# A change to a kernel

A Trainium2 kernel in Tile for eight cores. Each change is traced through the code before it is run; then its result is given, and at the end why.

## The inputs

From the reference program:

~~~python
kernel_name = 'mk_seq_postln_d1_jaxref_r4_cd425a'
~~~

The reference program's inputs, by name, type and shape, before any split over the cores:

~~~text
L0_attn_x: bfloat16 [8, 512, 256]
L0_attn_ln_w: bfloat16 [2, 256]
L0_attn_ln_b: bfloat16 [2, 256]
L0_attn_in_proj_w: bfloat16 [2, 1160, 256]
L0_attn_conv_w: bfloat16 [2, 640, 4]
L0_attn_conv_b: bfloat16 [2, 640]
L0_attn_dt_bias: bfloat16 [2, 8]
L0_attn_A_log: bfloat16 [2, 8]
L0_attn_D: bfloat16 [2, 8]
L0_attn_rms_w: bfloat16 [2, 512]
L0_attn_out_proj_w: bfloat16 [2, 256, 512]
L0_ffn_gate_w: bfloat16 [256, 8]
L0_ffn_gate_b: bfloat16 [8]
L0_ffn_w1: bfloat16 [8, 256, 2048]
L0_ffn_b1: bfloat16 [8, 2048]
L0_ffn_w2: bfloat16 [8, 1024, 256]
L0_ffn_b2: bfloat16 [8, 256]
~~~

## The kernel

This version passes the check below.

~~~python
import concourse.bass as bass
from concourse import mybir
from concourse import replica_groups as rg
F32 = mybir.dt.float32
F16 = mybir.dt.float16
BF16 = mybir.dt.bfloat16
ALU = mybir.AluOpType
ACT = mybir.ActivationFunctionType
EPS = 1e-5
CAP = 192
PRIO = 400
def input_shard_spec():
    return {"L0_attn_x": (("core_a", "core_b", "hbm"), None, None)}
def kernel(tc, ins, outs):
    nc = tc.nc
    V, S, G, T = nc.vector, nc.scalar, nc.gpsimd, nc.tensor
    out = outs[0]
    P = 128
    x_d = ins["L0_attn_x"]
    from contextlib import ExitStack
    with ExitStack() as es:
        cst = es.enter_context(tc.sbuf_pool(name="cst", bufs=1))
        sm = es.enter_context(tc.sbuf_pool(name="sm", bufs=2))
        aes = ExitStack()
        aw = aes.enter_context(tc.sbuf_pool(name="aw", bufs=1))
        wp = aes.enter_context(tc.sbuf_pool(name="wp", bufs=1))
        wk2 = aes.enter_context(tc.sbuf_pool(name="wk2", bufs=2))
        wk4 = aes.enter_context(tc.sbuf_pool(name="wk4", bufs=4))
        wk3 = aes.enter_context(tc.sbuf_pool(name="wk3", bufs=3))
        psM = aes.enter_context(tc.psum_pool(name="psM", bufs=2))
        psE = aes.enter_context(tc.psum_pool(name="psE", bufs=2))
        psS = aes.enter_context(tc.psum_pool(name="psS", bufs=1))
        xb = cst.tile([P, 4, 256], BF16, name="xb")
        nc.sync.dma_start(xb[:], x_d[0].rearrange("(c p) d -> p c d", p=P))
        wn, wdt, won = [], [], []
        rows = aw.tile([26, P], BF16, name="rows")
        cwr = aw.tile([10, 512], BF16, name="cwr")
        dtbr = aw.tile([1, 16], BF16, name="dtbr")
        AD = aw.tile([P, 2, 16], BF16, name="AD")
        def load_w(l):
            w_d = ins["L0_attn_in_proj_w"]
            wn.append(wp.tile([P, 9, 256], BF16, name=f"wn{l}"))
            wdt.append(wp.tile([8, 256], BF16, name=f"wdt{l}"))
            won.append(wp.tile([P, 2, 512], BF16, name=f"won{l}"))
            nc.sync.dma_start(wn[l][:, 4:9, :], w_d[l, 512:1152, :].rearrange("(j p) d -> p j d", p=P))
            nc.sync.dma_start(wdt[l][:], w_d[l, 1152:1160, :])
            nc.sync.dma_start(wn[l][:, 0:4, :], w_d[l, 0:512, :].rearrange("(j p) d -> p j d", p=P))
            nc.sync.dma_start(won[l][:], ins["L0_attn_out_proj_w"][l].rearrange("(j p) d -> p j d", p=P))
        nc.scalar.dma_start(rows[10:14, :], ins["L0_attn_ln_w"][:, :].rearrange("l (j p) -> (l j) p", p=P))
        nc.scalar.dma_start(rows[14:18, :], ins["L0_attn_ln_b"][:, :].rearrange("l (j p) -> (l j) p", p=P))
        nc.scalar.dma_start(rows[0:10, :], ins["L0_attn_conv_b"][:, :].rearrange("l (j p) -> (l j) p", p=P))
        nc.scalar.dma_start(rows[18:26, :], ins["L0_attn_rms_w"][:, :].rearrange("l (j p) -> (l j) p", p=P))
        nc.gpsimd.dma_start(cwr[:], ins["L0_attn_conv_w"][:, :, :].rearrange("l (j p) k -> (l j) (p k)", p=P))
        load_w(0)
        nc.gpsimd.dma_start(dtbr[:], ins["L0_attn_dt_bias"][:, :].rearrange("(o l) h -> o (l h)", o=1))
        nc.gpsimd.dma_start(AD[:, 0, :], ins["L0_attn_A_log"][:, :].flatten().partition_broadcast(P))
        nc.gpsimd.dma_start(AD[:, 1, :], ins["L0_attn_D"][:, :].flatten().partition_broadcast(P))
        load_w(1)
        gwb = cst.tile([P, 2, 8], BF16, name="gwb")
        nc.sync.dma_start(gwb[:], ins["L0_ffn_gate_w"][:, :].rearrange("(k p) e -> p k e", p=P))
        gbb = cst.tile([1, 8], BF16, name="gbb")
        nc.sync.dma_start(gbb[:], ins["L0_ffn_gate_b"][:].rearrange("(o e) -> o e", o=1))
        b1b = cst.tile([P, P], BF16, name="b1b")
        nc.sync.dma_start(b1b[:], ins["L0_ffn_b1"][:, :].rearrange("e (j p) -> (e j) p", p=P))
        b2b = cst.tile([8, 256], BF16, name="b2b")
        nc.sync.dma_start(b2b[:], ins["L0_ffn_b2"][:, :])
        w1s, w2s = [], []
        def load_expert(e, pool):
            w = pool.tile([P, 2, 2048], BF16, name=f"w1_{e}")
            nc.sync.dma_start(w[:], ins["L0_ffn_w1"][e].rearrange("(k p) f -> p k f", p=P))
            w1s.append(w)
            w = pool.tile([P, 8, 256], BF16, name=f"w2_{e}")
            nc.sync.dma_start(w[:], ins["L0_ffn_w2"][e].rearrange("(k p) f -> p k f", p=P))
            w2s.append(w)
        for e in range(6):
            load_expert(e, cst)
        nc.scalar.preload_act_table_set("natural_log_exp_and_others")
        wz = cst.tile([P, 256], F16, name="wz")
        V.memset(wz[:], 1.0)
        ones = cst.tile([P, P], F16, name="ones")
        V.memset(ones[:], 1.0)
        nhalf = cst.tile([P, 4], F32, name="nhalf")
        V.memset(nhalf[:], -0.5)
        epsT = cst.tile([P, 1], F32, name="epsT")
        V.memset(epsT[:], EPS)
        def sel(nm, op, pat, base, cm, dt=F16):
            t = cst.tile([P, P], dt, name=nm)
            G.affine_select(out=t[:], in_=ones[:], pattern=pat, compare_op=op, fill=0.0, base=base, channel_multiplier=cm)
            return t
        identb = sel("identb", ALU.is_equal, [[-1, P]], 0, 1, BF16)
        ident = sel("ident", ALU.is_equal, [[-1, P]], 0, 1)
        tri_inc = sel("tri_inc", ALU.is_ge, [[1, P]], 0, -1)
        tri_gt = sel("tri_gt", ALU.is_gt, [[-1, P]], 0, 1)
        tri_lt = sel("tri_lt", ALU.is_gt, [[1, P]], 0, -1)
        iotai = cst.tile([P, CAP], mybir.dt.int32, name="iotai")
        G.iota(iotai[:], pattern=[[1, CAP]], base=1, channel_multiplier=0)
        iota = cst.tile([P, CAP], F16, name="iota")
        G.tensor_copy(iota[:], iotai[:])
        gw = cst.tile([P, 2, 8], F16, name="gw")
        G.tensor_copy(gw[:], gwb[:])
        b1 = cst.tile([P, 8, 16], F32, name="b1")
        b2 = cst.tile([8, 256], F16, name="b2")
        G.tensor_copy(b2[:], b2b[:])
        vec = aw.tile([P, 26], F32, name="vec")
        cwf = aw.tile([P, 4, 10], F32, name="cwf")
        Aneg = aw.tile([P, 16], F32, name="Aneg")
        Dp = aw.tile([P, 2, 4], F32, name="Dp")
        BTs = []
        for i in range(2):
            t = aw.tile([P, 256], F16, name=f"BT{i}")
            V.memset(t[64:128, :], 0.0)
            BTs.append(t)
        pres = []
        for l in range(2):
            t = aw.tile([P, 5, 516], F16, name=f"pre{l}")
            V.memset(t[:, :, 0:4], 0.0)
            pres.append(t)
        WT = [aw.tile([P, 2, 1160], F16, name=f"WT{l}") for l in range(2)]
        WoT = [aw.tile([P, 4, 256], F16, name=f"WoT{l}") for l in range(2)]
        dconv = [aw.tile([P, 5, 4, P], F16, name=f"dconv{l}") for l in range(2)]
        dD = [aw.tile([P, 4, P], F16, name=f"dD{l}") for l in range(2)]
        def warm(ps, n, rhs=None):
            for _ in range(n):
                T.matmul(ps[:, 256:512], wz[:, 0:128], wz[:] if rhs is None else rhs, start=False, stop=True, skip_group_check=True)
        def prep_vec():
            ps = psM.tile([P, 26], BF16, name="mm", tag="mm")
            T.transpose(ps[:], rows[:], identb[0:26, 0:26])
            V.tensor_copy(vec[:], ps[:])
        def prep_cw():
            ps = psM.tile([P, 4, 10], BF16, name="mm", tag="mm")
            for k in range(4):
                T.transpose(ps[:, k, :], cwr[:].rearrange("r (p k) -> r k p", k=4)[:, k, :], identb[0:10, 0:10])
            V.tensor_copy(cwf[:], ps[:])
        def prep_b1():
            ps = psM.tile([P, P], BF16, name="mm", tag="mm")
            T.transpose(ps[:], b1b[:], identb[:])
            V.tensor_copy(b1[:].rearrange("p e j -> p (e j)"), ps[:])
        def prep_AD():
            S.activation(Aneg[:], AD[:, 0, :], ACT.Exp)
            G.tensor_scalar(Aneg[:], Aneg[:], -1.0, None, ALU.mult)
            for l in range(2):
                for hh in range(2):
                    G.tensor_copy(Dp[64 * hh:64 * hh + 64, l, :], AD[64 * hh:64 * hh + 64, 1, :].rearrange("p (l q two) -> p l q two", l=2, two=2)[:, l, :, hh])
        def prep_xbc(l):
            for k in range(2):
                ps = psM.tile([P, 5, P], BF16, name="mm", tag="mm")
                for j in range(5):
                    T.transpose(ps[:, j, :], wn[l][:, 4 + j, k * P:(k + 1) * P], identb[:])
                S.copy(WT[l][:, k, 512:1152], ps[:].rearrange("p a b -> p (a b)"))
            ps = psM.tile([P, 2, 8], BF16, name="mm", tag="mm")
            for k in range(2):
                T.transpose(ps[:, k, :], wdt[l][:, k * P:(k + 1) * P], identb[0:8, 0:8])
            S.copy(WT[l][:, :, 1152:1160], ps[:])
        def prep_z(l):
            for k in range(2):
                ps = psM.tile([P, 4, P], BF16, name="mm", tag="mm")
                for j in range(4):
                    T.transpose(ps[:, j, :], wn[l][:, j, k * P:(k + 1) * P], identb[:])
                S.copy(WT[l][:, k, 0:512], ps[:].rearrange("p a b -> p (a b)"))
        def prep_o(l):
            ps = psM.tile([P, 4, 256], BF16, name="mm", tag="mm")
            for j in range(4):
                for m in range(2):
                    T.transpose(ps[:, j, m * P:(m + 1) * P], won[l][:, m, j * P:(j + 1) * P], identb[:])
            for j in range(4):
                V.tensor_scalar(WoT[l][:, j, :], ps[:, j, :], vec[:, 18 + 4 * l + j:19 + 4 * l + j], None, ALU.mult)
        def prep_dconv(l, eng):
            for j in (4, 0, 1, 2, 3):
                for k in range(4):
                    eng.tensor_scalar(dconv[l][:, j, k, :], ident[:], cwf[:, k, 5 * l + j:5 * l + j + 1], None, ALU.mult)
        def prep_dD(l, eng):
            for j in range(4):
                eng.tensor_scalar(dD[l][:, j, :], ident[:], Dp[:, l, j:j + 1], None, ALU.mult)
        x1T = cst.tile([P, 2, 512], F16, name="x1T")
        hn = [cst.tile([P, 4, 256], F32, name=f"hn{l}") for l in range(2)]
        hx = cst.tile([P, 4, 256], F32, name="hx")
        hs = [xb, hn[0]]
        res = [xb, hx]
        x1h = cst.tile([P, 4, 256], F16, name="x1h")
        Ps0 = cst.tile([P, 4, 2 * CAP], F16, name="Ps0")
        xg0 = cst.tile([P, 2, 2 * CAP], F16, name="xg0")
        gmv = cst.tile([P, 4, 2], F32, name="gmv")
        grs = cst.tile([P, 4], F32, name="grs")
        lg = cst.tile([P, 4, 8], F32, name="lg")
        m8 = cst.tile([P, 4, 8], F32, name="m8")
        mk = cst.tile([P, 4, 8], F16, name="mk")
        posm = cst.tile([P, 4, 8], F32, name="posm")
        st = {}
        def ln2(src, c0, dst, tag, pool):
            bs = sm.tile([P, 2, 6], F32, name="bs" + tag)
            mv = sm.tile([P, 2, 2], F32, name="mv" + tag)
            rs = sm.tile([P, 2], F32, name="rs" + tag)
            for c in range(2):
                V.bn_stats(bs[:, c, :], src[:, c0 + c, :])
                V.bn_aggr(mv[:, c, :], bs[:, c, :])
            if pool:
                V.tensor_scalar(rs[:], mv[:, :, 1], EPS, None, ALU.add)
                G.tensor_tensor(rs[:], rs[:], nhalf[:, 0:2], ALU.pow)
            else:
                S.activation(rs[:], mv[:, :, 1], ACT.Ln, bias=epsT[:])
                S.activation(rs[:], rs[:], ACT.Exp, scale=-0.5)
            for c in range(2):
                V.tensor_scalar(dst(c), src[:, c0 + c, :], mv[:, c, 0:1], rs[:, c:c + 1], ALU.subtract, ALU.mult)
        def A_steps(l, g):
            D = st[(l, g)] = {}
            c0 = 2 * g
            def a0():
                u = D["u"] = wk2.tile([P, 2, 256], F16, name="u")
                ln2(hs[l], c0, lambda c: u[:, c, :], "a", (l, g) == (1, 1))
            def a1():
                uT = D["uT"] = wk2.tile([P, 2, 256], F16, name="uT")
                pst = psM.tile([P, 4, 2, P], F16, name="mm", tag="mm")
                ps = pst[:, 0:2]
                if (l, g) != (0, 0):
                    for k in range(6):
                        T.transpose(pst[:, 3, 1, :], ident[:], ident[:])
                if (l, g) == (1, 1):
                    for k in range(12):
                        T.transpose(pst[:, 3, 1, :], st[(1, 0)]["E"][:, 1, 0, :], ident[:])
                for k in range(2):
                    for c in range(2):
                        T.transpose(ps[:, k, c, :], D["u"][:, c, k * P:(k + 1) * P], ident[:])
                for k in range(2):
                    w, b = vec[:, 10 + 2 * l + k:11 + 2 * l + k], vec[:, 14 + 2 * l + k:15 + 2 * l + k]
                    if (k == 0 and (l, g) != (1, 0)) or (l, g) == (1, 1):
                        V.tensor_scalar(uT[:, k, :], ps[:, k].rearrange("p c t -> p (c t)"), w, b, ALU.mult, ALU.add)
                    else:
                        S.activation(uT[:, k, :], ps[:, k].rearrange("p c t -> p (c t)"), ACT.Identity, bias=b, scale=w)
            def a2():
                pst = psS.tile([P, 512], F32, name="sm", tag="sm")
                ps = pst[:, 0:16].rearrange("p (c h) -> p c h", c=2)
                for c in range(2):
                    T.matmul(ps[:, c, :], ones[0:1, :], dtbr[:, 8 * l:8 * l + 8], start=(c == 0), stop=False, skip_group_check=True)
                    for k in range(2):
                        T.matmul(ps[:, c, :], D["uT"][:, k, c * P:(c + 1) * P], WT[l][:, k, 1152:1160], start=False, stop=(k == 1), skip_group_check=True)
                D["pdt"] = ps
            def a2s():
                ps = D["pdt"]
                ab = sm.tile([P, 2, 8], F32, name="ab")
                S.activation(ab[:], ps, ACT.Abs)
                S.activation(ab[:], ab[:], ACT.Exp, scale=-1.0)
                S.activation(ab[:], ab[:], ACT.Ln, bias=1.0)
                dt = D["dt"] = wk2.tile([P, 2, 8], F32, name="dt")
                V.scalar_tensor_tensor(dt[:], ps, 0.0, ab[:], ALU.max, ALU.add)
                dA = sm.tile([P, 2, 8], F32, name="dA")
                V.tensor_tensor(dA[:], dt[:], Aneg[:, 8 * l:8 * l + 8].unsqueeze(1).broadcast_to([P, 2, 8]), ALU.mult)
                dAh = D["dAh"] = wk2.tile([P, 2, 8], F16, name="dAh")
                V.tensor_scalar(dAh[:], dA[:], -30000.0, None, ALU.max)
                Wt = D["Wt"] = [wk3.tile([P, 8, P], F16, name="Wt") for _ in range(2)]
                for c in range(2):
                    for eng, o in ((V, slice(0, 4)), (G, slice(4, 8))):
                        eng.tensor_tensor(Wt[c][:, o], tri_inc[:].unsqueeze(1).broadcast_to([P, 4, P]),
                                          dAh[:, c, o].unsqueeze(2).broadcast_to([P, 4, P]), ALU.mult)
            def a3(js):
                def f():
                    ps = psM.tile([P, 2, 256], F32, name="mm", tag="mm")
                    n = len(js)
                    for i, j in enumerate(js):
                        for k in range(2):
                            T.matmul(ps[:, i, :], WT[l][:, k, 512 + j * P:512 + (j + 1) * P], D["uT"][:, k, :], start=(i == 0 and k == 0), stop=(k == 1), skip_group_check=True)
                    (S.copy if (js[0] == 0 and (l, g) != (1, 1)) or (l, g) == (1, 0) else V.tensor_copy)(pres[l][:, js[0]:js[0] + n, 4 + 256 * g:260 + 256 * g], ps[:, 0:n, :])
                return f
            def a4():
                ps = psS.tile([P, 2, 8], F32, name="sm", tag="sm")
                T.matmul(ps[:].rearrange("p c h -> p (c h)"), tri_gt[:], D["dAh"][:].rearrange("p c h -> p (c h)"), start=True, stop=True)
                de = D["de"] = wk2.tile([P, 2, 8], F16, name="de")
                S.activation(de[:], ps[:], ACT.Exp)
                D["L"] = [wk4.tile([P, 8, P], F16, name="L") for _ in range(2)]
                D["E"] = wk2.tile([P, 2, 4, P], F16, name="E")
                D["El"] = wk2.tile([P, 2, 4, 1], F32, name="El")
            def a5(c, q):
                def f():
                    ps = psE.tile([P, 4, P], F32, name="pe", tag="pe")
                    T.matmul(ps[:], tri_gt[:], D["Wt"][c][:, 4 * q:4 * q + 4, :], start=True, stop=True)
                    S.activation(D["L"][c][:, 4 * q:4 * q + 4, :], ps[:], ACT.Exp)
                return f
            def a5e(c):
                def f():
                    ps = psE.tile([P, 4, P], F32, name="pe", tag="pe")
                    for hh in range(2):
                        T.matmul(ps[64 * hh:64 * hh + 64], ones[:, 0:64], D["Wt"][c][:].rearrange("p (q two) t -> p q two t", two=2)[:, :, hh, :], start=True, stop=True, skip_group_check=True)
                    S.activation(D["E"][:, c], ps[:], ACT.Exp)
                    S.activation(D["El"][:, c], ps[:, :, P - 1:P], ACT.Exp)
                return f
            def a6(js):
                def f():
                    if js[0] == 4:
                        D["xT"] = wk2.tile([P, 4, 256], F16, name="xT")
                        D["CC"] = wk2.tile([P, 256], F16, name="CC")
                        D["BT"] = BTs[g]
                    ps = psM.tile([P, 2, 256], F32, name="mm", tag="mm")
                    for i, j in enumerate(js):
                        for k in range(4):
                            T.matmul(ps[:, i, :], dconv[l][:, j, k, :], pres[l][:, j, 256 * g + 1 + k:256 * g + 257 + k], start=(i == 0 and k == 0), stop=(k == 3), skip_group_check=True)
                    for i, j in enumerate(js):
                        cb = vec[:, 5 * l + j:5 * l + j + 1]
                        if j < 4:
                            S.activation(D["xT"][:, j, :], ps[:, i, :], ACT.Silu, bias=cb)
                        else:
                            S.activation(D["BT"][0:64, :], ps[0:64, i, :], ACT.Silu, bias=cb[0:64])
                            S.activation(D["CC"][64:128, :], ps[64:128, i, :], ACT.Silu, bias=cb[64:128])
                            V.tensor_copy(D["CC"][0:64, :], D["CC"][64:128, :])
                return f
            def a7(jp):
                def f():
                    if jp == 0:
                        D["zs"] = wk2.tile([P, 4, 256], F16, name="zs")
                    ps = psM.tile([P, 2, 256], F32, name="mm", tag="mm")
                    for i in range(2):
                        j = 2 * jp + i
                        for k in range(2):
                            T.matmul(ps[:, i, :], WT[l][:, k, j * P:(j + 1) * P], D["uT"][:, k, :], start=(i == 0 and k == 0), stop=(k == 1), skip_group_check=True)
                    S.activation(D["zs"][:, 2 * jp:2 * jp + 2, :], ps[:], ACT.Silu)
                return f
            def hp(f):
                def g():
                    with tc.high_priority(offset=PRIO):
                        f()
                return g
            H = dict(ln=hp(a0), uT=hp(a1), dt=hp(a2), sp=hp(a2s), p4=a3((4,)), p01=a3((0, 1)), p23=a3((2, 3)), de=a4)
            C = dict(L=[a5(0, 0), a5(0, 1), a5(1, 0), a5(1, 1)], E=[a5e(0), a5e(1)], bc=a6((4,)), x=[a6((0, 1)), a6((2, 3))], z=[a7(0), a7(1)])
            return H, C
        def B_pre(l, g):
            D = st[(l, g)]
            def p0():
                px = psS.tile([P, 2, 4, P], F16, name="px", tag="px")
                for cc in range(2):
                    for j in range(4):
                        T.transpose(px[:, cc, j, :], D["xT"][:, j, cc * P:cc * P + P], ident[:])
                pb = psS.tile([P, 2, P], F16, name="pbt", tag="sm")
                for cc in range(2):
                    T.transpose(pb[:, cc, :], D["BT"][:, cc * P:cc * P + P], ident[:])
                xdt = D["xdt"] = wk2.tile([P, 2, 8, 64], F16, name="xdt")
                Bt = D["Bt"] = wk2.tile([P, 2, 64], F16, name="Bt")
                S.copy(Bt[:], pb[:, :, 0:64])
                D["xdd"] = []
                for cc in range(2):
                    V.tensor_tensor(xdt[:, cc], px[:, cc].rearrange("p a (b q) -> p (a b) q", q=64),
                                    D["dt"][:, cc, :].unsqueeze(2).broadcast_to([P, 8, 64]), ALU.mult)
                    if 2 * g + cc < 3:
                        xdd = wk2.tile([P, 8, 64], F16, name="xdd")
                        G.tensor_tensor(xdd[:], xdt[:, cc], D["de"][:, cc, :].unsqueeze(2).broadcast_to([P, 8, 64]), ALU.mult)
                        D["xdd"].append(xdd)
            def p1():
                pg = psS.tile([P, 2, P], F32, name="pg", tag="pb")
                for cc in range(2):
                    T.matmul(pg[:, cc, :], D["BT"][:, cc * P:cc * P + P], D["CC"][:, cc * P:cc * P + P], start=(cc == 0), stop=True, skip_group_check=True)
                Gm = wk2.tile([P, 2, P], F16, name="Gm")
                V.tensor_tensor(Gm[:], pg[:], tri_inc[:].unsqueeze(1).broadcast_to([P, 2, P]), ALU.mult)
                D["M"] = []
                for cc in range(2):
                    M = wk2.tile([P, 8, P], F16, name="M")
                    V.tensor_tensor(M[:], D["L"][cc][:], Gm[:, cc, :].unsqueeze(1).broadcast_to([P, 8, P]), ALU.mult)
                    D["M"].append(M)
                    if 2 * g + cc > 0:
                        (G if (l, g) == (1, 1) else V).tensor_tensor(D["E"][:, cc], D["E"][:, cc], D["CC"][:, cc * P:cc * P + P].unsqueeze(1).broadcast_to([P, 4, P]), ALU.mult)
            return [p0, p1]
        def B_steps(l, g, cc):
            D = st[(l, g)]
            c = 2 * g + cc
            cs = slice(cc * P, cc * P + P)
            R = {}
            def b2():
                py = R["py"] = (psE.tile([P, 4, P], F32, name="pe", tag="pe") if (g, cc) == (1, 1) else psS.tile([P, 4, P], F32, name="py", tag="py"))
                for q in range(4):
                    T.matmul(py[:, q, :], dD[l][:, q, :], D["xT"][:, q, cs], start=(q == 0), stop=False, skip_group_check=True)
                if c > 0:
                    S0 = st[(l, "S")]
                    for h in range(8):
                        o = slice((h % 2) * 64, (h % 2) * 64 + 64)
                        T.matmul(py[o, h // 2, :], S0[o, h // 2, :], D["E"][o, cc, h // 2, :], start=False, stop=False, skip_group_check=True)
            def b3():
                py = R["py"]
                for h in range(8):
                    o = (h % 2) * 64
                    T.matmul(py[o:o + 64, h // 2, :], D["xdt"][:, cc, h, :], D["M"][cc][:, h, :], start=False, stop=True, skip_group_check=True)
                if cc == 0:
                    D["yz"] = wk2.tile([P, 4, 256], F16, name="yz")
                if c < 3:
                    pS = psS.tile([P, 4, 64], F32, name="pb", tag="pb")
                    for hh in range(2):
                        T.matmul(pS[64 * hh:64 * hh + 64], D["Bt"][:, cc, :], D["xdd"][cc][:].rearrange("p (q two) x -> p q two x", two=2)[:, :, hh, :], start=True, stop=True, skip_group_check=True)
                    Sn = wk2.tile([P, 4, 64], F16, name="Sn")
                    if c == 0:
                        V.tensor_copy(Sn[:], pS[:])
                    else:
                        tmp = wk2.tile([P, 4, 64], F32, name="tmp")
                        (G if l == 1 else V).tensor_tensor(tmp[:], st[(l, "S")][:], D["El"][:, cc].broadcast_to([P, 4, 64]), ALU.mult)
                        V.tensor_tensor(Sn[:], pS[:], tmp[:], ALU.add)
                    st[(l, "S")] = Sn
                V.tensor_tensor(D["yz"][:, :, cs], py[:], D["zs"][:, :, cs], ALU.mult)
                sq = R["sq"] = wk2.tile([P, 4, P], BF16, name="sq")
                if (l, g) == (1, 1):
                    S.activation(sq[:], D["yz"][:, :, cs], ACT.Square)
                else:
                    V.tensor_tensor(sq[:], D["yz"][:, :, cs], D["yz"][:, :, cs], ALU.mult)
            def b4():
                pqt = psS.tile([P, 512], F32, name="sm", tag="sm")
                pq = pqt[:, 0:1]
                if l == 1 or c == 3:
                    warm(pqt, 4)
                for j in range(4):
                    T.matmul(pq, R["sq"][:, j, :], ones[:, 0:1], start=(j == 0), stop=(j == 3), skip_group_check=True)
                rr = sm.tile([P, 1], F32, name="rr")
                V.tensor_scalar(rr[:], pq, 1.0 / 512.0, EPS, ALU.mult, ALU.add)
                G.tensor_tensor(rr[:], rr[:], nhalf[:, 0:1], ALU.pow)
                po = psS.tile([P, 256], F32, name="pb", tag="pb")
                for j in range(4):
                    T.matmul(po[:], D["yz"][:, j, cs], WoT[l][:, j, :], start=(j == 0), stop=(j == 3))
                V.scalar_tensor_tensor(hn[l][:, c, :], po[:], rr[:], res[l][:, c, :], ALU.mult, ALU.add)
                if l == 0:
                    G.tensor_tensor(hx[:, c, :], hn[0][:, c, :], xb[:, c, :], ALU.add)
            return [b2, b3, b4]
        def G_steps(c):
            ya = hn[1][:, c, :]
            def g0():
                bs = sm.tile([P, 6], F32, name="gbs")
                V.bn_stats(bs[:], ya)
                V.bn_aggr(gmv[:, c, :], bs[:])
                S.activation(grs[:, c:c + 1], gmv[:, c, 1:2], ACT.Ln, bias=epsT[:])
                S.activation(grs[:, c:c + 1], grs[:, c:c + 1], ACT.Exp, scale=-0.5)
                V.tensor_scalar(x1h[:, c, :], ya, gmv[:, c, 0:1], grs[:, c:c + 1], ALU.subtract, ALU.mult)
            def g1():
                ps = psE.tile([P, 8, P], F16, name="pe", tag="pe")
                for k in range(6):
                    T.transpose(ps[:, 7, :], ident[:], ident[:])
                for k in range(2):
                    T.transpose(ps[:, k, :], x1h[:, c, k * P:(k + 1) * P], ident[:])
                (S.copy if c > 1 else V.tensor_copy)(x1T[:, :, c * P:(c + 1) * P], ps[:, 0:2, :])
                pgt = psM.tile([P, 512], F32, name="mm", tag="mm")
                pg = pgt[:, 0:8]
                T.matmul(pg, ones[0:1, :], gbb[:], start=True, stop=False, skip_group_check=True)
                warm(pgt, 3)
                for k in range(2):
                    T.matmul(pg, x1T[:, k, c * P:(c + 1) * P], gw[:, k, :], start=False, stop=(k == 1), skip_group_check=True)
                st[("pg", c)] = pg
            def g2():
                pg = st[("pg", c)]
                V.max(m8[:, c, :], pg)
                V.tensor_scalar(mk[:, c, :], pg, m8[:, c, 1:2], None, ALU.is_ge)
                ppt = psS.tile([P, 512], F32, name="px", tag="px")
                pp = ppt[:, 0:8]
                warm(ppt, 3)
                for i in range(c):
                    T.matmul(pp, ones[:], mk[:, i, :], start=(i == 0), stop=False, skip_group_check=True)
                T.matmul(pp, tri_lt[:], mk[:, c, :], start=(c == 0), stop=True, skip_group_check=True)
                V.scalar_tensor_tensor(posm[:, c, :], pp, 1.0, mk[:, c, :], ALU.add, ALU.mult)
                for i in range(2):
                    V.tensor_scalar(Ps0[:, c, i * CAP:(i + 1) * CAP], iota[:], posm[:, c, i:i + 1], None, ALU.is_equal)
                if c == 0:
                    st["gat"] = [psS.tile([P, 512], F32, name="py", tag="py"), psS.tile([P, 512], F32, name="pb", tag="pb")]
                for k in range(2):
                    T.matmul(st["gat"][k][:, 0:2 * CAP], x1h[:, c, k * P:(k + 1) * P], Ps0[:, c, :], start=(c == 0), stop=(c == 3), skip_group_check=True)
                if c == 3:
                    fin = psE.tile([P, 512], F32, name="pe", tag="pe")
                    for n, rhs in ((8, mk[:, 3, :].unsqueeze(1).broadcast_to([P, 16, 8])), (5, Ps0[:, 3, 0:P])):
                        for _ in range(n):
                            T.matmul(fin[:, 0:P], wz[:, 0:P], rhs, start=True, stop=True, skip_group_check=True)
                if c == 3:
                    silu_set()
                    V.tensor_copy(xg0[:, 0, :], st["gat"][0][:, 0:2 * CAP])
                    S.copy(xg0[:, 1, :], st["gat"][1][:, 0:2 * CAP])
                V.tensor_copy(lg[:, c, :], pg)
            return [g0, g1, g2]
        def merge(a, b):
            i = 0
            for n, f in enumerate(a):
                f()
                while i < len(b) and (i + 1) * len(a) <= (n + 1) * len(b):
                    b[i]()
                    i += 1
            for f in b[i:]:
                f()
        def exp_set():
            nc.scalar.preload_act_table_set("natural_log_exp_and_others")
        def silu_set():
            nc.scalar.preload_act_table_set("silu_and_others")
        def run(*fs):
            for f in fs:
                f()
        order = tc.manual_schedule(engines={mybir.EngineType.Activation})
        with order:
            (H0, C0), (H1, C1) = A_steps(0, 0), A_steps(0, 1)
            wps = psS.tile([P, 512], F32, name="py", tag="py")
            T.matmul(wps[:], ones[:], wz[:, 0:1].broadcast_to([P, 512]), start=True, stop=True, skip_group_check=True)
            warm(wps, 18)
            H0["ln"]()
            warm(wps, 6, st[(0, 0)]["u"][:, 0, :])
            prep_vec()
            prep_cw()
            H1["ln"]()
            H0["uT"]()
            warm(wps, 6, st[(0, 0)]["uT"][:, 0, :])
            prep_AD()
            prep_xbc(0)
            run(H0["dt"], H0["sp"], H0["p4"], H0["p01"], H0["p23"], H0["de"])
            prep_dconv(0, V)
            prep_dD(0, V)
            prep_z(0)
            run(H1["uT"], *C0["L"][:2], H1["dt"], *C0["L"][2:], *C0["E"], H1["sp"], H1["p4"], H1["p01"], H1["p23"], H1["de"])
            prep_xbc(1)
            run(silu_set, C0["bc"], *C0["x"], *C0["z"], exp_set)
            prep_o(0)
            Bp, B0, B1 = B_pre(0, 0), B_steps(0, 0, 0), B_steps(0, 0, 1)
            run(*C1["L"][:2], Bp[0], *C1["L"][2:], Bp[1], *C1["E"], silu_set, *B0[:2], C1["bc"], B0[2], *B1[:2], *C1["x"], B1[2], *C1["z"], exp_set)
            prep_dconv(1, V)
            prep_dD(1, V)
            (H2, C2), (H3, C3) = A_steps(1, 0), A_steps(1, 1)
            Bp, B0, B1 = B_pre(0, 1), B_steps(0, 1, 0), B_steps(0, 1, 1)
            run(H2["ln"], Bp[0], Bp[1], H2["uT"], B0[0], H2["dt"], H2["sp"], B0[1], H2["p4"], H2["p01"], H2["p23"], H2["de"], B0[2], *B1)
            run(*C2["L"], *C2["E"], H3["ln"], H3["uT"], H3["dt"], H3["sp"], H3["p4"], H3["p01"], H3["p23"], H3["de"])
            prep_z(1)
            run(silu_set, C2["bc"], *C2["x"], *C2["z"], exp_set)
            prep_o(1)
            prep_b1()
            Bp, B0, B1 = B_pre(1, 0), B_steps(1, 0, 0), B_steps(1, 0, 1)
            run(*C3["L"][:2], Bp[0], *C3["L"][2:], Bp[1], *C3["E"], silu_set, *B0[:2], C3["bc"], B0[2], *B1[:2], *C3["x"])
            Bp3, B2, B3 = B_pre(1, 1), B_steps(1, 1, 0), B_steps(1, 1, 1)
            Gs = [G_steps(c) for c in range(4)]
            run(Bp3[0], B1[2], *C3["z"], exp_set)
            run(Bp3[1], Gs[0][0], Gs[1][0], B2[0], B2[1], B3[0], B3[1], B2[2], B3[2])
            run(*Gs[0][1:], *Gs[1][1:])
            for i in range(3):
                run(Gs[2][i], Gs[3][i])
        aes.close()
        wk = es.enter_context(tc.sbuf_pool(name="moe", bufs=1))
        wk2 = es.enter_context(tc.sbuf_pool(name="moe2", bufs=2))
        wk3 = es.enter_context(tc.sbuf_pool(name="moe3", bufs=4))
        psH = es.enter_context(tc.psum_pool(name="psH", bufs=4))
        psG = es.enter_context(tc.psum_pool(name="psG", bufs=2))
        psO = es.enter_context(tc.psum_pool(name="psO", bufs=1))
        for e in (6, 7):
            load_expert(e, wk)
        Ps = [Ps0] + [wk.tile([P, 4, 2 * CAP], F16, name=f"Ps{p}") for p in range(1, 4)]
        Pw = [wk.tile([P, 4, 2 * CAP], F16, name=f"Pw{p}") for p in range(4)]
        def slots(p):
            for c in range(4):
                for i in range(2):
                    e = 2 * p + i
                    V.tensor_scalar(Ps[p][:, c, i * CAP:(i + 1) * CAP], iota[:], posm[:, c, e:e + 1], None, ALU.is_equal)
        def wslots(p):
            for c in range(4):
                for i in range(2):
                    e = 2 * p + i
                    G.tensor_scalar(Pw[p][:, c, i * CAP:(i + 1) * CAP], iota[:], posm[:, c, e:e + 1], Wg[:, c, e:e + 1], ALU.is_equal, ALU.mult)
        acct = [psO.tile([P, 2, 256], F32, name=f"acc{g}") for g in range(2)]
        acc = [acct[c // 2][:, c % 2, :] for c in range(4)]
        xgs, pts, ats, yws = {}, {}, {}, {}
        def gather(p):
            xg = wk2.tile([P, 2, 2 * CAP], F16, name="xg")
            for k in range(2):
                ps = psG.tile([P, 2 * CAP], F32, name="gt", tag="gt")
                for c in range(4):
                    T.matmul(ps[:], x1h[:, c, k * P:(k + 1) * P], Ps[p][:, c, :], start=(c == 0), stop=(c == 3))
                (V.tensor_copy if k == 0 else S.copy)(xg[:, k, :], ps[:])
            xgs[p] = xg
        def ptrans(p):
            pt = wk2.tile([P, 3, 4, P], F16, name="pt")
            for hf in range(2):
                ps = psG.tile([P, 6, P], F16, name="gt", tag="gt")
                for i in range(6):
                    b, c = divmod(hf * 6 + i, 4)
                    T.transpose(ps[:, i, :], Pw[p][:, c, b * P:(b + 1) * P], ident[:])
                (V.tensor_copy if hf == 0 else S.copy)(pt[:].rearrange("p b c t -> p (b c) t")[:, hf * 6:hf * 6 + 6, :], ps[:])
            pts[p] = pt
        def w1(p, i, fs):
            e = 2 * p + i
            if p not in ats:
                ats[p] = wk2.tile([P, 8, 2 * CAP], BF16, name="at")
            o = slice(i * CAP, (i + 1) * CAP)
            for f in fs:
                ps = psH.tile([P, 2, CAP], F32, name="h", tag="h")
                for g in range(2):
                    col = (1 - g) * 1024 + f * P
                    for k in range(2):
                        T.matmul(ps[:, g, :], w1s[e][:, k, col:col + P], xgs[p][:, k, o], start=(g == 0 and k == 0), stop=(k == 1), skip_group_check=True)
                sg = wk3.tile([P, CAP], BF16, name="sg")
                S.activation(sg[:], ps[:, 0, :], ACT.Silu, bias=b1[:, e, 8 + f:9 + f])
                V.scalar_tensor_tensor(ats[p][:, f, o], ps[:, 1, :], b1[:, e, f:f + 1], sg[:], ALU.add, ALU.mult)
        def w2(p, last=False):
            yw = wk2.tile([P, 3, 256], BF16, name="yw")
            at = ats[p]
            for b in range(3):
                ps = psH.tile([P, 256], F32, name="y", tag="h")
                if b == 1:
                    for i in range(2):
                        for f in range(8):
                            T.matmul(ps[64 * i:64 * i + 64, :], at[:, f, P + 64 * i:P + 64 * i + 64], w2s[2 * p + i][:, f, :],
                                     start=(f == 0), stop=(f == 7), skip_group_check=True)
                else:
                    for f in range(8):
                        T.matmul(ps[:], at[:, f, b * P:(b + 1) * P], w2s[2 * p + b // 2][:, f, :], start=(f == 0), stop=(f == 7))
                (V.tensor_copy if b == 1 else S.copy)(yw[:, b, :], ps[:])
            yws[p] = yw
        def scatter(p):
            order = [(b, c) for b in range(3) for c in range(4)]
            if p == 3:
                order = [(0, 0), (0, 1), (1, 0), (1, 1), (0, 2), (2, 0), (2, 1), (0, 3), (1, 2), (1, 3), (2, 2), (2, 3)]
            for b, c in order:
                T.matmul(acc[c], pts[p][:, b, c, :], yws[p][:, b, :], start=False, stop=(p == 3 and b == 2), skip_group_check=True)
        with tc.manual_schedule(engines={mybir.EngineType.PE, mybir.EngineType.Activation, mybir.EngineType.Pool}):
            xgs[0] = xg0
            for c in range(4):
                T.matmul(acc[c], ident[:], x1h[:, c, :], start=(c % 2 == 0), stop=False, skip_group_check=True)
            mid = sm.tile([P, 4, 1], F32, name="mid")
            V.tensor_tensor(mid[:], m8[:, :, 0:1], m8[:, :, 1:2], ALU.add)
            ex = sm.tile([P, 4, 8], F32, name="ex")
            V.scalar_tensor_tensor(ex[:], mid[:].broadcast_to([P, 4, 8]), -0.5, lg[:], ALU.mult, ALU.add)
            S.activation(ex[:], ex[:], ACT.Tanh)
            V.tensor_scalar(ex[:], ex[:], 0.5, 0.5, ALU.mult, ALU.add)
            Wg = sm.tile([P, 4, 8], F32, name="Wg")
            V.tensor_tensor(Wg[:], ex[:], mk[:], ALU.mult)
            Wgh = sm.tile([P, 4, 8], F16, name="Wgh")
            V.tensor_copy(Wgh[:], Wg[:])
            ppt = psG.tile([P, 512], F32, name="pp", tag="gt")
            pp = ppt[:, 0:8]
            for c in range(4):
                T.matmul(pp, ones[:], mk[:, c, :], start=(c == 0), stop=(c == 3), skip_group_check=True)
            mxf = sm.tile([P, 1], F32, name="mxf")
            V.tensor_reduce(mxf[:], pp, mybir.AxisListType.X, ALU.max)
            mxi = sm.tile([P, 1], mybir.dt.int32, name="mxi")
            V.tensor_copy(mxi[:], mxf[:])
            wslots(0)
            slots(1)
            pwt = psG.tile([8, 4, P], F16, name="pwt", tag="gt")
            w1(0, 0, range(0, 2))
            for c in range(4):
                T.transpose(pwt[:, c, :], Wgh[:, c, :], ident[:])
            WgT = sm.tile([8, 4, P], F16, name="WgT")
            S.copy(WgT[:], pwt[:])
            w1(0, 0, range(2, 4))
            for c in range(4):
                T.matmul(acc[c], WgT[:, c, :], b2[:], start=False, stop=False, skip_group_check=True)
            for p in range(4):
                w1(p, 0, range(4, 8))
                if p == 0:
                    over = nc.values_load(mxi[0:1, 0:1], min_val=0, max_val=512)
                w1(p, 1, range(0, 4))
                if p < 3:
                    gather(p + 1)
                w1(p, 1, range(4, 8))
                ptrans(p)
                if p < 3:
                    if p < 2:
                        slots(p + 2)
                    wslots(p + 1)
                if p == 3:
                    nc.scalar.preload_act_table_set("natural_log_exp_and_others")
                w2(p)
                if p < 3:
                    w1(p + 1, 0, range(0, 4))
                scatter(p)
            with tc.If(over > CAP):
                Wov = wk.tile([P, 4, 8], F32, name="Wov")
                V.tensor_scalar(Wov[:], posm[:], float(CAP), None, ALU.is_gt)
                V.tensor_tensor(Wov[:], Wov[:], Wg[:], ALU.mult)
                for e in range(8):
                    for c in range(4):
                        at = wk.tile([P, 8, P], BF16, name="ato")
                        for f in range(8):
                            ps = psH.tile([P, 2, P], F32, name="h", tag="h")
                            for g in range(2):
                                col = (1 - g) * 1024 + f * P
                                for k in range(2):
                                    T.matmul(ps[:, g, :], w1s[e][:, k, col:col + P], x1T[:, k, c * P:(c + 1) * P], start=(g == 0 and k == 0), stop=(k == 1), skip_group_check=True)
                            sg = wk3.tile([P, P], BF16, name="sg")
                            S.activation(sg[:], ps[:, 0, :], ACT.Silu, bias=b1[:, e, 8 + f:9 + f])
                            V.scalar_tensor_tensor(at[:, f, :], ps[:, 1, :], b1[:, e, f:f + 1], sg[:], ALU.add, ALU.mult)
                        ps = psH.tile([P, 256], F32, name="y", tag="h")
                        for f in range(8):
                            T.matmul(ps[:], at[:, f, :], w2s[e][:, f, :], start=(f == 0), stop=(f == 7))
                        yo = wk.tile([P, 256], F32, name="yo")
                        V.tensor_scalar(yo[:], ps[:], Wov[:, c, e:e + 1], None, ALU.mult)
                        V.tensor_tensor(acc[c], acc[c], yo[:], ALU.add)
                nc.scalar.preload_act_table_set("natural_log_exp_and_others")
        obs = [wk.tile([P, 256], BF16, name=f"ob{c}") for c in range(4)]
        every = [wk.tile([P, 8, 256], BF16, name=f"every{c}") for c in range(4)]
        bs, mv, rs = ([wk.tile([P, n], F32, name=f"o{t}{c}") for c in range(4)] for n, t in ((6, "bs"), (2, "mv"), (1, "rs")))
        with tc.manual_schedule(engines={mybir.EngineType.DVE, mybir.EngineType.Activation}):
            for g in range(2):
                for c in (2 * g, 2 * g + 1):
                    V.bn_stats(bs[c][:], acc[c])
                    V.bn_aggr(mv[c][:], bs[c][:])
                    S.activation(rs[c][:], mv[c][:, 1:2], ACT.Ln, bias=epsT[:])
                    S.activation(rs[c][:], rs[c][:], ACT.Exp, scale=-0.5)
                for c in (2 * g, 2 * g + 1):
                    V.tensor_scalar(obs[c][:], acc[c], mv[c][:, 0:1], rs[c][:], ALU.subtract, ALU.mult)
        o_d = out[:, :, :].rearrange("r (c p) d -> p r c d", p=P)
        with tc.collective(replica_groups=[list(range(8))], shared_outs=[t[:] for t in every], sems=4) as cc:
            for arm in tc.SwitchCoreId([mybir.EngineType.Pool, mybir.EngineType.SP, mybir.EngineType.Activation], n=128):
                rank = arm.logical % 8
                base = arm.logical - rank
                root = rg.PhysicalAddress.from_phys(rg.logical_to_physical_core_id(base))
                for c in range(4):
                    cc.remote_dma(every[c][:, rank, :], obs[c][:], remote_sem=cc.sems[c],
                                  pid=root.pnc, routing_id=root.rid, dma_engine_mask=rg.get_dma_mask_from_physical(arm.pa.phys, root.phys))
                if rank == 0:
                    total = sum(rg.get_dma_mask_from_physical(rg.logical_to_physical_core_id(base + r), root.phys).bit_count() for r in range(8))
                    for c in range(4):
                        cc.wait_inc(cc.sems[c], total, acquire=[every[c][:]])
                        (nc.sync if c % 2 == 0 else nc.scalar).dma_start(out=o_d[:, :, c, :], in_=every[c][:])
~~~

## The check

Each version is built for the chip and then run in the instruction-level simulator with its race detector on. The run must end, and the outputs must be finite and agree with the reference within bounds. A version can fail by a data race, a semaphore race, a deadlock, NaN or inf, wrong values, a read of memory that it has not written, or a refusal by the build. The simulator fills memory that was never written with NaN and refuses most reads of bytes that still belong to an earlier tile. Tile gives a tile its slot at its first write; tiles of one tag take their slots in the order in which the code first writes them, while other ready work may be reordered; a deadlock over slots is found when the kernel is built.

## Change 1, to the kernel above

~~~diff
--- before.py
+++ after.py
@@ -203,13 +203,14 @@
                 V.tensor_scalar(dst(c), src[:, c0 + c, :], mv[:, c, 0:1], rs[:, c:c + 1], ALU.subtract, ALU.mult)
         def A_steps(l, g):
             D = st[(l, g)] = {}
+            hps, hpt = (psE, "pe") if (l, g) == (1, 1) else (psM, "mm")
             c0 = 2 * g
             def a0():
                 u = D["u"] = wk2.tile([P, 2, 256], F16, name="u")
                 ln2(hs[l], c0, lambda c: u[:, c, :], "a", (l, g) == (1, 1))
             def a1():
                 uT = D["uT"] = wk2.tile([P, 2, 256], F16, name="uT")
-                pst = psM.tile([P, 4, 2, P], F16, name="mm", tag="mm")
+                pst = hps.tile([P, 4, 2, P], F16, name=hpt, tag=hpt)
                 ps = pst[:, 0:2]
                 if (l, g) != (0, 0):
                     for k in range(6):
@@ -253,7 +254,7 @@
                                           dAh[:, c, o].unsqueeze(2).broadcast_to([P, 4, P]), ALU.mult)
             def a3(js):
                 def f():
-                    ps = psM.tile([P, 2, 256], F32, name="mm", tag="mm")
+                    ps = hps.tile([P, 2, 256], F32, name=hpt, tag=hpt)
                     n = len(js)
                     for i, j in enumerate(js):
                         for k in range(2):
@@ -508,13 +509,15 @@
             (H2, C2), (H3, C3) = A_steps(1, 0), A_steps(1, 1)
             Bp, B0, B1 = B_pre(0, 1), B_steps(0, 1, 0), B_steps(0, 1, 1)
             run(H2["ln"], Bp[0], Bp[1], H2["uT"], B0[0], H2["dt"], H2["sp"], B0[1], H2["p4"], H2["p01"], H2["p23"], H2["de"], B0[2], *B1)
-            run(*C2["L"], *C2["E"], H3["ln"], H3["uT"], H3["dt"], H3["sp"], H3["p4"], H3["p01"], H3["p23"], H3["de"])
             prep_z(1)
-            run(silu_set, C2["bc"], *C2["x"], *C2["z"], exp_set)
             prep_o(1)
+            run(*C2["L"], *C2["E"], silu_set)
+            Bp, B0, B1 = B_pre(1, 0), B_steps(1, 0, 0), B_steps(1, 0, 1)
+            with tc.manual_schedule(engines={mybir.EngineType.PE}):
+                run(C2["bc"], C2["x"][0], H3["ln"], H3["uT"], C2["x"][1], C2["z"][0], H3["dt"], C2["z"][1])
+                run(Bp[0], exp_set, H3["sp"], H3["p4"], H3["p01"], H3["p23"], H3["de"])
+            run(Bp[1], *C3["L"], *C3["E"], silu_set, *B0[:2], C3["bc"], B0[2], *B1[:2], *C3["x"])
             prep_b1()
-            Bp, B0, B1 = B_pre(1, 0), B_steps(1, 0, 0), B_steps(1, 0, 1)
-            run(*C3["L"][:2], Bp[0], *C3["L"][2:], Bp[1], *C3["E"], silu_set, *B0[:2], C3["bc"], B0[2], *B1[:2], *C3["x"])
             Bp3, B2, B3 = B_pre(1, 1), B_steps(1, 1, 0), B_steps(1, 1, 1)
             Gs = [G_steps(c) for c in range(4)]
             run(Bp3[0], B1[2], *C3["z"], exp_set)
~~~

### Trace

1. The diff, in order.
 - Hunk 1 adds `hps, hpt`, which is `psE`/"pe" for (1,1) and `psM`/"mm" otherwise.
 - Hunk 1 also moves the transpose tile `pst` of `a1` to that pool.
 - Hunk 2 moves the `a3` tile to the same pool.
 - Hunk 3 reorders the tail. `prep_o(1)` comes earlier and `prep_b1` later. C2's L and E steps run first, then `silu_set`. A nested `manual_schedule(engines={PE})` block covers C2's remaining steps, H3's steps and `Bp[0]`. After it come `Bp[1]`, C3's L and E steps and the B steps.

2. Shapes under "pe". `pst` is [P,4,2,128] F16, which is 8·128·2 = 2048 bytes. The `a3` tile is [P,2,256] F32, also 2048 bytes. Each is one bank, the same as the [P,4,P] F32 tiles already under "pe". The PSUM count is 2 (mm) + 2 (pe) + 4 (`psS` tags px, sm, pb, py) = 8 banks, the same as before. Space is settled.

3. Are names bound before use? `hps` and `hpt` are bound in `A_steps` and read by its closures. `Bp, B0, B1 = B_pre(1, 0), ...` now precedes the nested block. Its closures read D["xT"], D["BT"], D["dt"] and D["de"] when called, and `C2["bc"]`, `C2["x"]` and `H2` run before `Bp[0]`. `H3["uT"]` reads `st[(1, 0)]["E"][:,1,0,:]`, which `C2["E"]` writes earlier. `H3["ln"]` reads hn[0] chunks 2 and 3, which `B0[2]` and `B1[2]` of (0,1) write earlier. Every name has a writer first.

4. Does interleaving C2's conv with H3 disturb `pres[1]`? C2's `a6` reads columns 256·0+1+k to 257+k, so at k=3 it reads 4..259. H3's `a3` writes 4+256·1 = 260 to 515. The ranges are disjoint. `BTs[0]` belongs to (1,0) and `BTs[1]` to (1,1), so nothing is shared there.

5. SBUF slots. `Wt` has 3 slots. H3's two tiles are numbers 7 and 8. Tile 7 needs tile 4 (C1's) free and tile 8 needs tile 5 (C2's c=0) free. The readers of both, `C1` and `C2["L"]`/`C2["E"]`, are earlier in the code. For `xdd` (2 slots), the tiles of (1,0) are numbers 4 and 5 and need tiles 2 and 3. Their readers are in B_steps(0,0,1) and B_steps(0,1,0), also earlier. `L` has 4 slots and C3's tiles need group (0,1)'s, which `Bp[1]` of (0,1) has consumed. No cycle arises here.

6. "pe" slots. C2's six L/E tiles are drained by Activation Exps that precede `silu_set`. H3's uT, p4, p01 and p23 tiles are drained by VectorE: for (1,1) `a1` takes `V.tensor_scalar`, and the `a3` selector `(js[0] == 0 and (l, g) != (1, 1)) or (l, g) == (1, 0)` is false, giving `V.tensor_copy`. These release without the Activation queue.

7. "mm" slots inside the block. The users are C2's bc, x[0], x[1], z[0] and z[1]. Each is drained by a Silu that Activation reaches in the same order. H3's uT no longer sits among them. This passes.

8. `psS` has bufs=1, so each tag is one slot. The "sm" users in the new order are as follows.
 - `H3["dt"]`: `pst = psS.tile([P, 512], F32, name="sm", tag="sm")`, written by matmuls and kept as D["pdt"].
 - `C2["z"][1]` uses "mm" only.
 - `Bp[0]`: `pb = psS.tile([P, 2, P], F16, name="pbt", tag="sm")`, written by transposes.
 - `H3["sp"]` reads D["pdt"] with `S.activation(ab[:], ps, ACT.Abs)` and `V.scalar_tensor_tensor(dt[:], ps, ...)`.
 - `H3["de"]`: "sm" again.

 So `pb` is first written between the write of the dt tile and the dt tile's only readers. Can the single slot be freed in time?

9. Trace of that question. The dt tile takes the slot, since tiles of a tag are first written in code order. The first transpose into `pb` needs the slot, so it needs the dt tile's release, which depends on all accessors, the Abs in `H3["sp"]` among them. Activation is under `order = tc.manual_schedule(engines={mybir.EngineType.Activation})`, so it keeps code order. On it `S.copy(Bt[:], pb[:, :, 0:64])` of `Bp[0]` comes first, then `exp_set`, then the Abs. That copy waits for the transposes into `pb`. The chain is: transposes → dt tile released → Abs → `S.copy(Bt)` → transposes. It is closed.

10. Can `high_priority` break it? `hp(a2s)` raises the priority of `H3["sp"]`, but an engine in a manual schedule follows code order, so the Abs does not pass the copy. The STT on VectorE also reads `ab`, which follows from the Abs, so it cannot release the tile either. Within the nested block PE is held in code order too: p4, p01 and p23 queue behind `pb`'s transposes.

11. Does the nested block suspend the outer Activation order? It names only PE and is entered inside `with order:`. Nothing printed ends the outer schedule. If nesting replaced the set, Activation could hoist the Abs and the loop would open; the printed lines do not show this either way, and the Trainium skill does not say.

12. Comparison with the earlier order. There `H3["dt"], H3["sp"]` were adjacent, with `Bp[0]` of (1,0) only after `H3["de"]`. For H1, the steps between dt and sp are `C0["L"][2:]` and `C0["E"]`, which use "pe" only. For H2, dt and sp are adjacent. The crossing of "sm" is new and belongs to this change.

13. Remaining places. `prep_o(1)` and `prep_z(1)` read wn[1], won[1] and vec, all written earlier, and use "mm" tiles drained by their own copies. `prep_b1` fills b1 before the MoE part reads it. The table sets fit: Silu for bc, x and z, then `exp_set` before the Abs, Exp and Ln of sp. `Bp[1]` uses "pb", whose earlier readers are done. No further fault.

14. Weighing. The one fault is the one-slot cycle on "sm" between D["pdt"] and `pb`, closed by the Activation order. It does not depend on timing, and a slot cycle is found when the kernel is built. The residual doubt is how nested manual schedules combine. Forecast: the build should report a deadlock.

Verdict before the run: it deadlocks (chance of passing: 14 in 100).

### Result

The version deadlocked.

~~~text
concourse.bass_interp.DeadlockException: Deadlock detected!
Tile pbt_1137 (needed by I-1138, InstMatmult from kernel.py::333) is waiting for a slot of tag 'sm' of pool 'psS' (bufs=1); all of that tag's slots are held by sm_1115.
If the tiles on a line above must be live at the same time, raise bufs= for their tag or give some of them another tag.
Core 0, ins I-1139, InstMatmult from kernel.py::333 deadlocked waiting for instruction I-1138, InstMatmult from kernel.py::333 to start in instruction I-1139
Core 0, ins I-1142, InstTensorCopy from kernel.py::336 deadlocked waiting for instruction I-1139, InstMatmult from kernel.py::333 to complete in instruction I-1142
Core 0, ins I-1142, InstTensorCopy from kernel.py::336 deadlocked waiting for instruction I-1138, InstMatmult from kernel.py::333 to complete in instruction I-1142
Core 0, ins I-1149, InstLoadActFuncSet from kernel.py::476 deadlocked waiting for instruction I-1142, InstTensorCopy from kernel.py::336 to start in instruction I-1149
Core 0, ins I-1151, InstActivation from kernel.py::241 deadlocked waiting for instruction I-1149, InstLoadActFuncSet from kernel.py::476 to start in instruction I-1151
Core 0, ins I-1152, InstActivation from kernel.py::242 deadlocked waiting for instruction I-1151, InstActivation from kernel.py::241 to complete in instruction I-1152
Core 0, ins I-1153, InstActivation from kernel.py::243 deadlocked waiting for instruction I-1152, InstActivation from kernel.py::242 to complete in instruction I-1153
Core 0, ins I-1155, InstTensorScalarPtr from kernel.py::245 deadlocked waiting for instruction I-1153, InstActivation from kernel.py::243 to complete in instruction I-1155
Core 0, ins I-1155, InstTensorScalarPtr from kernel.py::245 deadlocked waiting for instruction I-1151, InstActivation from kernel.py::241 to complete in instruction I-1155
Core 0, ins I-1157, InstTensorTensor from kernels/kernel.p
~~~

## Trying a fix

Steps 8 and 9 found this cycle: `pbt_1137` waits on I-1138 for the only 'sm' slot, held by `sm_1115`, while I-1151, the Abs, queues behind copy I-1142. Moving `H3["dt"]` after `Bp[0]` separates the two lifetimes without another bank.

~~~diff
--- before.py
+++ after.py
@@ -515,6 +515,6 @@
             Bp, B0, B1 = B_pre(1, 0), B_steps(1, 0, 0), B_steps(1, 0, 1)
             with tc.manual_schedule(engines={mybir.EngineType.PE}):
-                run(C2["bc"], C2["x"][0], H3["ln"], H3["uT"], C2["x"][1], C2["z"][0], H3["dt"], C2["z"][1])
-                run(Bp[0], exp_set, H3["sp"], H3["p4"], H3["p01"], H3["p23"], H3["de"])
+                run(C2["bc"], C2["x"][0], H3["ln"], H3["uT"], C2["x"][1], C2["z"][0], C2["z"][1])
+                run(Bp[0], H3["dt"], exp_set, H3["sp"], H3["p4"], H3["p01"], H3["p23"], H3["de"])
             run(Bp[1], *C3["L"], *C3["E"], silu_set, *B0[:2], C3["bc"], B0[2], *B1[:2], *C3["x"])
             prep_b1()
~~~

The copy into `Bt` now waits only for transposes that need no tile of H3's dt step, so it frees "sm" for the dt matmuls, and the Abs follows them. PSUM stays at 8 banks. The PE order places the dt matmuls behind `Bp[0]`, whose inputs all come from earlier steps. What remains is a second cycle that the first deadlock hid in the reordered tail; walking the slots of "mm", "pe", "pb", `Wt`, `L` and `E` shows none. Chance of passing: 88 in 100.

The patched version passed the check.

The run confirms that with `H3["dt"]` after `Bp[0]` the kernel builds and passes; the patched version was not run on a chip. The patch cures the fault and gives up the place of the dt matmuls ahead of `C2["z"][1]` and `Bp[0]`. The cause's "`pbt_1137` waits on I-1138" reverses the message, where the tile is "needed by I-1138" and waits for the slot. The nested PE order was not tested alone.

## Why change 1 failed

The rule is that a tile in a one-slot tag must reach its last reader without that reader standing behind work that needs the next tile of the tag. It comes from the check's description and the slot line of the message. Before the change, `H3["dt"]` and `H3["sp"]` were adjacent and `Bp[0]` of (1,0) came after `H3["de"]`, so each "sm" tile was read out before the next was written.

On a chip. The build stops while the instructions are being ordered, so no program exists and nothing reaches a chip.

The trace in hindsight. The forecast was right and reached the reported circle. Steps 8 and 9 decided it, and both hold: one found the new user between write and read, the other closed the chain through the Activation order.

Step 11 left open whether the nested block suspends the outer order. The failing run settles it for this version: the table load waits for the copy to start, and the Abs waits for the table load. In the patched version the same Activation order does no harm, since the copy precedes the first write of the dt tile.

To carry over. When steps are reordered around a one-slot tag, list each tile's first write and last use in the new order; another tile of that tag first written in between deadlocks if a pending use of the old tile stands, through a data dependency or the order of an engine held in code order, behind work that needs the new tile.
